# A change to a kernel

A Trainium2 kernel in raw Bass. Each change is traced through the code before it is run; then its result is given, and at the end why.

## The inputs

The reference program's inputs, by name, type and shape:

~~~text
x: float32 [3125, 256]
src: int32 [50000]
dst: int32 [50000]
edge_attr_16: float32 [50000, 16]
edge_attr_3: float32 [50000, 3]
edge_attr_4: float32 [50000, 4]
L0_gnn_W_up0: float32 [64, 64]
L0_gnn_W_up1: float32 [64, 64]
L0_gnn_M1: float32 [16, 64]
L0_gnn_M2: float32 [64, 64]
L0_gnn_M3: float32 [64, 64]
L0_gnn_M4: float32 [64, 256]
L0_gnn_W_lin0: float32 [64, 64]
L0_gnn_W_lin1: float32 [64, 64]
L0_gnn_Wsc0: float32 [64, 64]
L0_gnn_Wsc1: float32 [64, 64]
L0_gnn_Wc0: float32 [64, 5]
L0_gnn_Wc1: float32 [64, 4]
L0_gnn_WB0: float32 [64, 64]
L0_gnn_WB1: float32 [64, 64]
L0_gnn_gamma0: float32 [64]
L0_gnn_beta0: float32 [64]
L0_gnn_gamma1: float32 [64]
L0_ffn_Wr: float32 [256, 8]
L0_ffn_br: float32 [8]
L0_ffn_W1: float32 [8, 256, 256]
L0_ffn_b1: float32 [8, 256]
L0_ffn_g1: float32 [8, 256]
L0_ffn_be1: float32 [8, 256]
L0_ffn_m1: float32 [8, 256]
L0_ffn_v1: float32 [8, 256]
L0_ffn_W2: float32 [8, 256, 256]
L0_ffn_b2: float32 [8, 256]
L0_ffn_g2: float32 [8, 256]
L0_ffn_be2: float32 [8, 256]
L0_ffn_m2: float32 [8, 256]
L0_ffn_v2: float32 [8, 256]
L0_ffn_Wo: float32 [8, 256, 256]
L0_ffn_bo: float32 [8, 256]
L1_gnn_lin_src_w0: float32 [64, 64]
L1_gnn_lin_src_w1: float32 [64, 64]
L1_gnn_lin_dst_w0: float32 [64, 64]
L1_gnn_lin_dst_w1: float32 [64, 64]
L1_gnn_tp1_w00: float32 [64, 64]
L1_gnn_tp1_w11: float32 [64, 64]
L1_gnn_tp1_w01: float32 [64, 64]
L1_gnn_tp1_w10: float32 [64, 64]
L1_gnn_tp2_w00: float32 [64, 64]
L1_gnn_tp2_w11: float32 [64, 64]
L1_gnn_tp2_w01: float32 [64, 64]
L1_gnn_tp2_w10: float32 [64, 64]
L1_gnn_lin_hidden_w0: float32 [64, 64]
L1_gnn_lin_hidden_w1: float32 [64, 64]
L1_gnn_lin_scalar_w: float32 [64, 64]
L1_ffn_Wg: float32 [256, 8]
L1_ffn_bg: float32 [8]
L1_ffn_bias: float32 [8]
L1_ffn_W1: float32 [8, 256, 512]
L1_ffn_b1: float32 [8, 512]
L1_ffn_W2: float32 [8, 512, 256]
L1_ffn_b2: float32 [8, 256]
~~~

## The kernel

This version passes the check below. Parts that the changes do not touch are left out, as marked.

~~~python
from contextlib import ExitStack
import numpy as np
import concourse.bass as bass
from concourse import mybir
F32 = mybir.dt.float32
I32 = mybir.dt.int32
U32 = mybir.dt.uint32
ALU = mybir.AluOpType
ACT = mybir.ActivationFunctionType
AX = mybir.AxisListType.X
N, D, C, E = 3125, 256, 64, 50000
P = 125
# ... lines 13 to 17 left out
GT = 4
# ... lines 19 to 21 left out
R, HID = 16, 64
# ... lines 23 to 39 left out
def bc(ap, n, axis):
    v = ap.unsqueeze(axis)
    shape = list(v.shape)
    shape[axis] = n
    return v.broadcast_to(shape)
def linker(eng, sem):
    def link(ins):
        ins.then_inc(sem, 1)
        eng.wait_ge(sem, 1)
        eng.sem_inc(sem, -1)
# ... lines 50 to 56 left out
class Signals:
# ... lines 58 to 62 left out
    def get(self, phase, name):
        if name not in self.SHARED:
            return self.ctx.enter_context(self.nc.semaphore(f"{phase}_{name}"))
# ... lines 66 to 68 left out
def setup(nc, ctx, I, S):
    def sb(name, shape, dt=F32):
        return ctx.enter_context(nc.sbuf_tensor(name, shape, dt))
    def sem(name):
        return S.signals.get("su", name)
    S.x = sb("x_nodes", [P, NT, D])
    S.ident = sb("ident", [128, 128])
    S.ones = sb("ones", [P, 128])
    S.src = sb("src_idx", [P, ET], I32)
    S.dst = sb("dst_idx", [P, ET], I32)
    S.dstf = sb("dst_float", [P, ET])
    S.put = sb("scatter_idx", [P, ET], I32)
    S.sh0 = sb("edge_sh", [P, ET, 4])
    S.shn = sb("edge_unit", [P, ET, 3])
    S.q = sb("edge_q", [P, ET])
    S.wh = sb("w_hidden", [128, C])
    S.wm = sb("w_main", [128, D])
    S.lsc = sb("w_scalar", [C, C])
    S.wd = sb("w_vector", [128, 2, 128])
    S.before = sb("earlier_mask", [P, P])
    S.dump = sb("dump_row", [P, 1])
    S.table1 = nc.dram_tensor("table1", (N, D), F32, kind="Internal").ap()
    S.table2 = nc.dram_tensor("table2", (N, T2), F32, kind="Internal").ap()
    S.acc = [[nc.dram_tensor(f"acc{l}_{i}", (ACC_ROWS, D), F32, kind="Internal").ap() for i in range(GT)]
             for l in range(2)]
    with ExitStack() as loc:
        def tb(name, shape, dt=F32):
            return loc.enter_context(nc.sbuf_tensor(name, shape, dt))
# ... lines 97 to 110 left out
        loads = [(S.src[:, :], I["src_pt"]), (S.dst[:, :], I["dst_pt"]), (ev[:, :, :], I["ea3"]), (S.sh0[:, :, :], I["ea4"]),
# ... lines 112 to 115 left out
        with nc.Block() as block:
# ... lines 117 to 133 left out
            def _(pool):
# ... lines 135 to 138 left out
                link(nc.gpsimd.memset(S.before[:, :], 1.0))
                link(nc.gpsimd.affine_select(out=S.before[:, :], in_=S.before[:, :], compare_op=ALU.is_gt, fill=0.0,
# ... lines 141 to 143 left out
            def _(dve):
# ... lines 145 to 151 left out
                nc.vector.tensor_copy(S.dump[:, :], dumpi[:, :])
                dve.wait_ge(s_load, 16 * len(loads))
                nc.vector.tensor_copy(S.dstf[:, :], S.dst[:, :])
                link(nc.vector.tensor_tensor(sq[:, :, :], ev[:, :, :], ev[:, :, :], ALU.mult))
                link(nc.vector.tensor_reduce(nrm[:, :], sq[:, :, :], AX, ALU.add))
# ... lines 157 to 162 left out
                link(nc.vector.tensor_tensor(S.shn[:, :, :], ev[:, :, :], bc(nrm[:, :], 3, 2), ALU.mult))
                link(nc.vector.tensor_tensor(sq[:, :, :], S.shn[:, :, :], S.shn[:, :, :], ALU.mult))
                link(nc.vector.tensor_reduce(S.q[:, :], sq[:, :, :], AX, ALU.add))
# ... lines 166 to 211 left out
def normalise(nc, dve, link, x, h, st, s_var, s_std):
    for j in range(CT):
        ins = nc.vector.bn_stats(st[:, j, 0:6], x[:, j, :])
    link(ins)
    for j in range(CT):
        ins = nc.vector.bn_aggr(st[:, j, 6:8], st[:, j, 0:6])
# ... lines 218 to 222 left out
    for j in range(CT):
        ins = nc.vector.tensor_scalar(h[:, j, :], x[:, j, :], st[:, j, 6:7], st[:, j, 8:9], ALU.subtract, ALU.mult)
# ... lines 225 to 232 left out
        ins = nc.tensor.transpose(pst[:, i // 4, (i % 4) * P:(i % 4 + 1) * P], h[:, j, k * 128:(k + 1) * 128],
                                  ident[0:P, 0:P])
# ... lines 235 to 239 left out
        ins = nc.scalar.copy(o, pst[:, i, 0:2 * n * P].rearrange("p (j k e) -> p j k e", j=n, k=2))
# ... lines 241 to 250 left out
def first_nodes(nc, ctx, I, S):
    def sem(name):
        return S.signals.get("fn", name)
    with ExitStack() as loc:
        def tb(name, shape, dt=F32):
            return loc.enter_context(nc.sbuf_tensor(name, shape, dt))
# ... lines 257 to 265 left out
        with nc.Block() as block:
            @block.sync
            def _(sp):
# ... lines 269 to 274 left out
                with sp.Fori(0, CHUNKS) as c:
                    sp.wait_ge(s_upc, 1)
                    sp.sem_inc(s_upc, -1)
                    sp.dma_start(rows[:, bass.ds(c * CT, CT), :], up[:, :, :]).then_inc(s_upd, 16)
# ... lines 279 to 281 left out
            def _(dve):
                link = linker(dve, s_link)
                nc.vector.memset(bd[:, :, :], 0.0).then_inc(s_bz, 1)
                with dve.Fori(0, CHUNKS) as c:
                    normalise(nc, dve, link, S.x[:, bass.ds(c * CT, CT), :], h, st, s_var, s_std).then_inc(s_h, 1)
# ... lines 287 to 304 left out
            def _(act):
                act.sem_inc(s_upg, 1)
                with act.Fori(0, CHUNKS) as c:
# ... lines 308 to 322 left out
                    for b in range(3):
                        v, r = banks(pso, b)
                        ins = nc.scalar.copy(S.skip[:, bass.ds(c * CT + r.start, r.stop - r.start), :], v)
                    ins.then_inc(s_scc, 1)
class Edge:
    def __init__(self, it, c):
        self.g = it * UNROLL + c
        self.slot = c % 2
        self.use = it * (UNROLL // 2) + (c // 2 + 1)
        self.deep = c % UNROLL
        self.deep_use = it + (c // UNROLL + 1)
def edge_buffers(nc, loc, S, name):
    def tb(n, shape, dt=F32):
        return loc.enter_context(nc.sbuf_tensor(f"{name}_{n}", shape, dt))
    def sem(n):
        return S.signals.get(name, n)
    B = Buffers()
    B.take_i = [tb(f"gather_idx{s}", [P, GT], I32) for s in range(UNROLL)]
    B.put_i = [tb(f"scatter_idx{s}", [P, GT], I32) for s in range(2)]
    B.row = [tb(f"dst_row{s}", [128, GE], I32) for s in range(2)]
    B.same = [tb(f"same{s}", [P, GT, P]) for s in range(2)]
    B.msg = [tb(f"msg{s}", [P, GT, D]) for s in range(2)]
    B.sum = [tb(f"sum{s}", [P, GT, D]) for s in range(2)]
    B.got = [sem(f"gathered{s}") for s in range(UNROLL)]
    B.put = [sem(f"scattered{s}") for s in range(2)]
    B.row_in = [sem(f"dst_row_in{s}") for s in range(2)]
    B.row_free = sem("dst_row_free")
    B.idx_ready = sem("gather_index_ready")
    B.got_free = sem("gathered_free")
    B.msg_ready = sem("messages_ready")
    B.msg_free = sem("messages_used")
    B.sum_ps = sem("sums_in_psum")
    B.sum_ps_free = sem("sums_psum_free")
    B.sum_ready = sem("sums_ready")
    B.sum_free = sem("sums_scattered")
    B.put_free = sem("scatter_index_free")
    B.put_ready = sem("scatter_index_ready")
    B.own = sem("act_step")
    B.passed = sem("dma_waits_passed")
    return B
def edge_pool(nc, pool, B, table, got, acc):
    def gather(e):
        pool.wait_ge(B.idx_ready, 1)
        pool.sem_inc(B.idx_ready, -1)
        pool.wait_ge(B.got_free, 1)
        pool.sem_inc(B.got_free, -1)
        for j in range(GT):
            pool.indirect_dma_start(got(e.deep, j), None, table,
                                    bass.IndirectOffsetOnAxis(B.take_i[e.deep][:, j:j + 1], 0)).then_inc(B.got[e.deep], 16)
    def scatter(e, before):
        if before is not None:
            pool.wait_ge(B.put[before.slot], 16 * GT * before.use)
            pool.sem_inc(B.sum_free, 1)
            pool.sem_inc(B.put_free, 1)
        pool.wait_ge(B.put_ready, 1)
        pool.sem_inc(B.put_ready, -1)
        pool.wait_ge(B.sum_ready, 1)
        pool.sem_inc(B.sum_ready, -1)
        for j in range(GT):
            pool.indirect_dma_start(acc[j], bass.IndirectOffsetOnAxis(B.put_i[e.slot][:, j:j + 1], 0),
                                    B.sum[e.slot][:, j, :], None, compute_op=ALU.add).then_inc(B.put[e.slot], 16)
    for c in range(UNROLL):
        gather(Edge(0, c))
    def body(it, c):
        gather(Edge(it, c + 3))
        scatter(Edge(it, c - 1), Edge(it, c - 2) if c > 1 else None)
    for c in range(1, UNROLL + 1):
        body(0, c)
    with pool.Fori(0, PASSES - 1) as it:
        for c in range(1, UNROLL + 1):
            body(it, UNROLL + c)
    for c in range(G - 4, G):
        scatter(Edge(0, c), Edge(0, c - 1))
    for s in range(2):
        pool.wait_ge(B.put[s], 16 * GT * (G // 2))
def load_row(sp, I, B, e):
    sp.wait_ge(B.row_free, 1)
    sp.sem_inc(B.row_free, -1)
    sp.dma_start(B.row[e.slot][:, :], I["dst_row"][:, bass.ds(e.g * GE, GE)].broadcast_to([128, GE])).then_inc(
        B.row_in[e.slot], 16)
def make_same(nc, dve, S, B, e):
    dve.wait_ge(B.msg_free, 1)
    dve.sem_inc(B.msg_free, -1)
    dve.wait_ge(B.row_in[e.slot], 16 * e.use)
    dve.sem_inc(B.passed, 1)
    return nc.vector.tensor_tensor(B.same[e.slot][:, :, :],
                                   B.row[e.slot][0:P, :].rearrange("p (t f) -> p t f", t=GT),
                                   bc(S.dstf[:, bass.ds(e.g * GT, GT)], P, 2), ALU.is_equal)
def target(nc, dve, S, B, e):
    dve.wait_ge(B.put_free, 1)
    dve.sem_inc(B.put_free, -1)
    nc.vector.tensor_copy(B.put_i[e.slot][:, :], S.put[:, bass.ds(e.g * GT, GT)]).then_inc(B.put_ready, 1)
def sum_matmuls(nc, pe, B, e, pss):
    pe.wait_ge(B.msg_ready, 1)
    pe.sem_inc(B.msg_ready, -1)
    pe.wait_ge(B.sum_ps_free, 1)
    pe.sem_inc(B.sum_ps_free, -1)
    for j in range(GT):
# ... lines 421 to 430 stand in the diff
        ins = nc.scalar.copy(B.sum[e.slot][:, 2 * b:2 * b + 2, :],
                             pss[:, b, :].rearrange("p (n d) -> p n d", d=D))
    tell(act, ins, B.own, B.sum_ready, B.sum_ps_free)
def first_edges(nc, ctx, I, S):
    with ExitStack() as loc:
        def tb(name, shape, dt=F32):
            return loc.enter_context(nc.sbuf_tensor(f"e1_{name}", shape, dt))
        def sem(n):
            return S.signals.get("e1", n)
        B = edge_buffers(nc, loc, S, "e1")
        got = [tb(f"got{s}", [P, GT, D]) for s in range(UNROLL)]
        rbf = [tb(f"rbf{s}", [2 * R, HE]) for s in range(2)]
# ... lines 443 to 452 stand in the diff
        M1, M2, M3 = tb("M1", [2 * R, 2, HID]), tb("M2", [2 * HID, 2, HID]), tb("M3", [2 * HID, 2, HID])
        M4 = tb("M4", [2 * HID, D])
        ps_m = [loc.enter_context(nc.psum_tensor(f"e1_psm{i}", [2 * HID, 512], F32)) for i in range(2)]
        ps_w = loc.enter_context(nc.psum_tensor("e1_psw", [P, 2, 512], F32))
        pss = loc.enter_context(nc.psum_tensor("e1_pss", [P, 2, 512], F32))
        s_w, rbf_in = sem("weights"), [sem(f"rbf_in{s}") for s in range(2)]
# ... lines 459 to 464 stand in the diff
            sp.dma_start(rbf[e.slot][:, :], I["rbfT"][:, bass.ds(e.g * HE, HE)]).then_inc(rbf_in[e.slot], 16)
        with nc.Block() as block:
            @block.sync
            def _(sp):
                sp.wait_ge(s_zeroed, 1)
                for h in range(2):
                    for to, n in ((M1, "M1"), (M2, "M2"), (M3, "M3")):
                        k = to.shape[0] // 2
                        sp.dma_start(to[h * k:(h + 1) * k, h, :], I[n]).then_inc(s_w, 16)
                    sp.dma_start(M4[h * HID:(h + 1) * HID, :], I["M4"]).then_inc(s_w, 16)
                load_experts(nc, sp, S, 0)
                with sp.Fori(0, G // UNROLL) as it:
                    for c in range(UNROLL):
                        rbf_load(sp, Edge(it, c))
                        load_row(sp, I, B, Edge(it, c))
            @block.gpsimd
            def _(pool):
                edge_pool(nc, pool, B, S.table1, lambda s, j: got[s][:, j, :], S.acc[0])
            @block.tensor
            def _(pe):
                pe.sem_inc(rbf_free, 2)
                pe.sem_inc(B.msg_free, 2)
                pe.wait_ge(s_w, 16 * 8)
                def mlp1(e):
                    pe.wait_ge(rbf_in[e.slot], 16 * e.use)
                    pe.sem_inc(B.passed, 1)
                    nc.tensor.matmul(ps_m[0][:, 0:HE], M1[:, :, :].rearrange("p a b -> p (a b)"), rbf[e.slot][:, :], start=True, stop=True).then_inc(s_m, 1)
                def mlp(w, i):
                    pe.wait_ge(s_r, 1)
                    pe.sem_inc(s_r, -1)
                    nc.tensor.matmul(ps_m[1][:, 0:HE], w[:, :, :].rearrange("p a b -> p (a b)"), r[i][:, :], start=True, stop=True).then_inc(s_m, 1)
                def tpw(e):
                    pe.wait_ge(s_r, 1)
                    pe.sem_inc(s_r, -1)
                    pe.wait_ge(wp_free, 1)
                    pe.sem_inc(wp_free, -1)
                    for j in range(GT):
                        half = slice(j // 2 * HID, (j // 2 + 1) * HID)
                        ins = nc.tensor.matmul(ps_w[:, j // 2, (j % 2) * D:(j % 2 + 1) * D],
                                               r[2][half, (j % 2) * P:(j % 2 + 1) * P], M4[half, :], start=True, stop=True)
                    ins.then_inc(s_wp, 1)
                def body(it, c, sums=True):
                    mlp1(Edge(it, c + 1))
                    tpw(Edge(it, c))
                    mlp(M2, 0)
                    if sums:
                        sum_matmuls(nc, pe, B, Edge(it, c - 1), pss)
                    mlp(M3, 1)
                mlp1(Edge(0, 0))
                mlp(M2, 0)
                mlp(M3, 1)
                body(0, 0, False)
                with pe.Fori(0, PASSES) as it:
                    for c in range(1, UNROLL + 1):
                        body(it, c)
                body(0, G - 3)
                body(0, G - 2)
                last = Edge(0, G - 1)
                tpw(last)
                sum_matmuls(nc, pe, B, Edge(0, G - 2), pss)
                sum_matmuls(nc, pe, B, last, pss)
            @block.scalar
            def _(act):
                act.sem_inc(B.sum_free, 2)
                act.sem_inc(wp_free, 1)
                act.sem_inc(B.sum_ps_free, 1)
                def silu(i):
                    act.wait_ge(s_m, 1)
                    act.sem_inc(s_m, -1)
                    nc.scalar.activation(r[i][:, :], ps_m[min(i, 1)][:, 0:HE], ACT.Silu).then_inc(s_r, 1)
                    if i == 0:
                        act.sem_inc(rbf_free, 1)
                def tpw(e):
                    act.wait_ge(s_wp, 1)
                    act.sem_inc(s_wp, -1)
                    act.wait_ge(w_free, 1)
                    act.sem_inc(w_free, -1)
                    for j in range(GT):
                        v = ps_w[:, j // 2, (j % 2) * D:(j % 2 + 1) * D]
                        nc.scalar.activation(w[e.slot][:, j, 0:2 * C], v[:, 0:2 * C], ACT.Copy,
                                             scale=S.sh0[:, bass.ds(e.g * GT + j, 1), 0:1].rearrange("p a b -> p (a b)"))
                    for b in range(2):
# ... lines 547 to 556 stand in the diff
                        sums(Edge(it, c - 1))
                    silu(2)
                silu(0)
                silu(1)
                silu(2)
                body(0, 0, False)
                with act.Fori(0, PASSES) as it:
                    for c in range(1, UNROLL + 1):
                        body(it, c)
# ... lines 566 to 571 stand in the diff
            @block.vector
            def _(dve):
                link = linker(dve, s_link)
                nc.vector.memset(M1[:, :, :], 0.0)
                nc.vector.memset(M2[:, :, :], 0.0)
                link(nc.vector.memset(M3[:, :, :], 0.0))
                dve.sem_inc(s_zeroed, 1)
                dve.sem_inc(B.row_free, 2)
                dve.sem_inc(B.got_free, UNROLL)
                dve.sem_inc(B.put_free, 2)
                dve.sem_inc(w_free, 2)
# ... lines 583 to 598 stand in the diff
                    dve.wait_ge(w_ready, 1)
                    dve.sem_inc(w_ready, -1)
# ... lines 601 to 645 stand in the diff
                        body(it, c)
                body(0, G - 3, more=False)
                body(0, G - 2, more=False)
                body(0, G - 1, more=False, same=False)
                target(nc, dve, S, B, Edge(0, G - 1))
def load_sums(sp, acc, to, s_in, c):
    for i in range(GT):
        rows = acc[i][0:N, :].rearrange("(p t) d -> p t d", t=NT)
        sp.dma_start(to[:, i, :, :], rows[:, bass.ds(c * CT, CT), :]).then_inc(s_in, 16)
def last_nodes(nc, ctx, I, S):
    def sem(name):
        return S.signals.get("ln", name)
    with ExitStack() as loc:
        def tb(name, shape, dt=F32):
            return loc.enter_context(nc.sbuf_tensor("ln_" + name, shape, dt))
        a4 = tb("acc", [P, GT, CT, D])
        hT = tb("hT", [128, 2, CN])
        A, Bm, sq = tb("A", [P, CT, D]), tb("B", [P, CT, D]), tb("sq", [P, CT, 3, C])
        vv, a2, t1, t2, t3 = (tb(n, [P, CT, C]) for n in ("vv", "a2", "t1", "t2", "t3"))
        big = tb("squares", [P, NT, D])
        bd = tb("bd", [128, 4, 128])
        wc0, wc1 = tb("wc0", [P, 5, C]), tb("wc1", [P, 4, C])
        gam = tb("gam", [P, 3, C])
        mu = tb("mu", [P, C])
        var = tb("var", [P, 2, C])
        fac = tb("fac", [P, 4, C])
        pst = loc.enter_context(nc.psum_tensor("ln_pst", [128, 3, 512], F32))
        pso = loc.enter_context(nc.psum_tensor("ln_pso", [P, 3, 512], F32))
        pstat = loc.enter_context(nc.psum_tensor("ln_pstat", [128, 2, 512], F32))
        (s_bz, s_w, s_in, s_a4free, s_h, s_t, s_hT, s_A, s_Ac, s_B, s_t2, s_o, s_od, s_link, s_st, s_sq, s_var, s_std, s_cent,
         s_pass) = (sem(n) for n in (
             "bd_zero", "weights", "acc_in", "acc_free", "sum_ready", "turned", "hT_ready", "A_in_psum", "A_ready", "B_ready",
             "B_turned", "out_in_psum", "out_used", "dve_step", "stat_in_psum", "squares_ready", "variance", "deviation",
             "centred", "dma_waits_passed"))
        with nc.Block() as block:
            @block.sync
            def _(sp):
                for to, fr in ((wc0, I["Wc0r"]), (wc1, I["Wc1r"]), (gam, I["gam"])):
                    sp.dma_start(to[:, :, :].rearrange("p a b -> p (a b)"), fr.broadcast_to([P, fr.shape[1]])).then_inc(s_w, 16)
                sp.wait_ge(s_bz, 1)
                sp.sem_inc(s_bz, -1)
                for i, (a, b) in enumerate(((I["Wlin0"], I["Wlin1"]), (I["Wlin1"], I["Wlin1"]), (I["WB0"], I["WB1"]), (I["WB1"], I["WB1"]))):
                    sp.dma_start(bd[0:C, i, 0:C], a).then_inc(s_w, 16)
                    sp.dma_start(bd[C:128, i, C:128], b).then_inc(s_w, 16)
                with sp.Fori(0, CHUNKS) as c:
                    sp.wait_ge(s_a4free, 1)
                    sp.sem_inc(s_a4free, -1)
                    load_sums(sp, S.acc[0], a4, s_in, c)
            @block.vector
            def _(dve):
                link = linker(dve, s_link)
                nc.vector.memset(bd[:, :, :], 0.0).then_inc(s_bz, 1)
                dve.sem_inc(s_a4free, 1)
                dve.wait_ge(s_w, 16 * 11)
                TT, TS = nc.vector.tensor_tensor, nc.vector.tensor_scalar
                def w(t, i):
                    return bc(t[:, i, :], CT, 1)
                with dve.Fori(0, CHUNKS) as c:
                    dve.wait_ge(s_in, 16 * GT * c + 16 * GT)
                    dve.sem_inc(s_pass, 1)
                    TT(a4[:, 0, :, :], a4[:, 0, :, :], a4[:, 1, :, :], ALU.add)
                    link(TT(a4[:, 2, :, :], a4[:, 2, :, :], a4[:, 3, :, :], ALU.add))
                    TT(a4[:, 0, :, :], a4[:, 0, :, :], a4[:, 2, :, :], ALU.add).then_inc(s_h, 1)
# ... lines 709 to 731 left out
                    TT(Bm[:, :, C:D].rearrange("p t (k c) -> p t k c", k=3), A1, bc(t2[:, :, :], 3, 2), ALU.mult).then_inc(s_B, 1)
                    dve.wait_ge(s_o, 1)
                    dve.sem_inc(s_o, -1)
                    for b in range(3):
                        v, r = banks(pso, b)
                        k = S.skip[:, bass.ds(c * CT + r.start, r.stop - r.start), :]
# ... lines 738 to 742 left out
                TT(S.skip[:, :, 0:C], S.skip[:, :, 0:C], bc(mu[:, :], NT, 1), ALU.subtract).then_inc(s_cent, 1)
# ... lines 744 to 757 left out
                link(TT(S.skip[:, :, :], S.skip[:, :, :], bc(fac[:, :, :].rearrange("p a b -> p (a b)"), NT, 1), ALU.mult))
                link(TT(S.x[:, :, :], S.x[:, :, :], S.skip[:, :, :], ALU.add))
                link(TT(S.x[:, :, 0:C], S.x[:, :, 0:C], bc(gam[:, 1, :], NT, 1), ALU.add))
# ... lines 761 to 806 left out
def mixture(nc, ctx, I, S, layer, out=None):
# ... lines 808 to 810 left out
    def sem(name):
        return S.signals.get(pre, name)
    with ExitStack() as loc:
        def tb(name, shape, dt=F32):
            return loc.enter_context(nc.sbuf_tensor(pre + name, shape, dt))
# ... lines 816 to 843 left out
        with nc.Block() as block:
            @block.sync
            def _(sp):
                for to, fr in smalls:
                    sp.dma_start(to, fr).then_inc(s_w, 16)
                if layer:
# ... lines 850 to 854 left out
                    with sp.Fori(0, CHUNKS) as c:
                        sp.wait_ge(s_x, 1)
                        sp.sem_inc(s_x, -1)
                        sp.dma_start(rows[:, bass.ds(c * CT, CT), :], S.x[:, bass.ds(c * CT, CT), :]).then_inc(s_out, 16)
# ... lines 859 to 863 left out
            def _(dve):
# ... lines 865 to 869 left out
                if layer == 0:
# ... lines 871 to 873 left out
                    TT(bn[:, 1, :, :], bn[:, 1, :, :], bn[:, 3, :, :], ALU.subtract)
# ... lines 875 to 882 left out
                with dve.Fori(0, CHUNKS) as c:
                    x = S.x[:, bass.ds(c * CT, CT), :]
# ... lines 885 to 895 left out
                    link(TT(lg[:, :, :], psg.rearrange("p (t e) -> p t e", e=NEXP), bc(br[:, 0, :], CT, 1), ALU.add))
                    if layer == 0:
                        link(nc.vector.tensor_reduce(s1[:, :, 0], lg[:, :, :], AX, ALU.max))
                        TT(lg[:, :, :], lg[:, :, :], bc(s1[:, :, 0], NEXP, 2), ALU.subtract).then_inc(s_lg, 1)
                        dve.wait_ge(s_ex, 1)
                        dve.sem_inc(s_ex, -1)
                        link(nc.vector.tensor_reduce(s1[:, :, 1], ex[:, :, :], AX, ALU.add))
                        link(nc.vector.reciprocal(s1[:, :, 1], s1[:, :, 1]))
                        TT(wg[:, :, :], ex[:, :, :], bc(s1[:, :, 1], NEXP, 2), ALU.mult).then_inc(s_wg, 1)
                    else:
# ... lines 906 to 912 left out
                        TT(s1[:, :, 0], m8[:, :, 1], m8[:, :, 0], ALU.subtract).then_inc(s_lg, 1)
# ... lines 914 to 925 left out
                    for b in range(3):
                        v, r = banks(pso, b)
                        xk = S.x[:, bass.ds(c * CT + r.start, r.stop - r.start), :]
# ... lines 929 to 931 left out
                    for e in range(NEXP):
                        dve.wait_ge(s_o, 1)
                        dve.sem_inc(s_o, -1)
                        for j in range(CT):
                            xk = S.x[:, bass.ds(c * CT + j, 1), :].rearrange("p a d -> p (a d)")
# ... lines 937 to 1061 left out
def second_nodes(nc, ctx, I, S):
    def sem(name):
        return S.signals.get("sn", name)
    with ExitStack() as loc:
        def tb(name, shape, dt=F32):
            return loc.enter_context(nc.sbuf_tensor("sn_" + name, shape, dt))
# ... lines 1068 to 1070 left out
        s_link, s_var, s_std, s_h, s_t, s_hT, s_d, s_row, s_tab, s_rowfree = (sem(n) for n in (
            "dve_step", "variance", "deviation", "h_ready", "turned", "hT_ready", "vectors_in_psum", "row_ready", "table",
            "row_free"))
        with nc.Block() as block:
            @block.sync
            def _(sp):
                rows = S.table2.rearrange("(p t) d -> p t d", t=NT)
                with sp.Fori(0, CHUNKS) as c:
                    sp.wait_ge(s_row, 1)
                    sp.sem_inc(s_row, -1)
                    sp.dma_start(rows[:, bass.ds(c * CT, CT), :], row[:, :, :]).then_inc(s_tab, 16)
# ... lines 1082 to 1084 left out
            def _(dve):
                link = linker(dve, s_link)
                dve.sem_inc(s_rowfree, 1)
                with dve.Fori(0, CHUNKS) as c:
                    x = S.x[:, bass.ds(c * CT, CT), :]
# ... lines 1090 to 1121 left out
def second_edges(nc, ctx, I, S):
    with ExitStack() as loc:
        def tb(name, shape, dt=F32):
            return loc.enter_context(nc.sbuf_tensor(f"e2_{name}", shape, dt))
        def sem(n):
            return S.signals.get("e2", n)
        B = edge_buffers(nc, loc, S, "e2")
# ... lines 1129 to 1131 left out
        cs = [tb(f"c{s}", [P, GT, D]) for s in range(2)]
        ex = tb("exp", [P, GT, C])
        mx, nm, Z, ez, az = (tb(n, [P, GT]) for n in ("max", "neg_max", "Z", "ez", "az"))
        shz = tb("shz", [P, GT, 3])
        t = tb("t", [P, GT, C])
        prod = tb("prod", [P, GT, 3, C])
# ... lines 1138 to 1140 left out
        pss = loc.enter_context(nc.psum_tensor("e2_pss", [P, 2, 512], F32))
        (y_ready, yx_ps, yx_ready, h_ps, relu_ready, c_ps, c_ps_free, c_ready, c_free, nm_ready, e_ready, az_ready, dz_ready,
# ... lines 1143 to 1145 left out
        with nc.Block() as block:
# ... lines 1147 to 1156 left out
            def _(pe):
# ... lines 1158 to 1173 left out
                                         start=True, stop=True)
                    pe.wait_ge(relu_ready, 1)
                    pe.sem_inc(relu_ready, -1)
                    for j in range(GT):
                        o = (j % 2) * D
                        nc.tensor.matmul(p_c[:, j // 2, o + 3 * C:o + D], yx[:, j * P:(j + 1) * P], S.wm[:, 3 * C:D],
                                         start=True, stop=False)
                        ins = nc.tensor.matmul(p_c[:, j // 2, o + 3 * C:o + D], rl[:, j * P:(j + 1) * P], S.lsc[:, :],
                                               start=False, stop=True)
                    ins.then_inc(c_ps, 1)
                def body(it, c, sums=True):
                    if sums:
                        sum_matmuls(nc, pe, B, Edge(it, c - 1), pss)
                    turn_in(Edge(it, c + 2))
                    main(Edge(it, c + 2))
                for c in range(2):
                    turn_in(Edge(0, c))
                    main(Edge(0, c))
                body(0, 0, False)
                with pe.Fori(0, PASSES) as it:
                    for c in range(1, UNROLL + 1):
                        body(it, c)
                body(0, G - 3)
                for c in range(G - 3, G):
                    sum_matmuls(nc, pe, B, Edge(0, c), pss)
            @block.scalar
            def _(act):
                act.sem_inc(B.sum_free, 2)
                act.sem_inc(B.sum_ps_free, 1)
                act.sem_inc(c_ps_free, 1)
                def yx_copy():
                    act.wait_ge(yx_ps, 1)
                    act.sem_inc(yx_ps, -1)
                    nc.scalar.copy(yx[:, :], p_t[:, 0:GE]).then_inc(yx_ready, 1)
                def relu():
                    act.wait_ge(h_ps, 1)
                    act.sem_inc(h_ps, -1)
                    nc.scalar.activation(rl[:, :], p_h[:, 0:GE], ACT.Relu).then_inc(relu_ready, 1)
                def c_copy(e):
                    act.wait_ge(c_ps, 1)
                    act.sem_inc(c_ps, -1)
                    act.wait_ge(c_free, 1)
                    act.sem_inc(c_free, -1)
                    for b in range(2):
                        ins = nc.scalar.copy(cs[e.slot][:, 2 * b:2 * b + 2, :], p_c[:, b, :].rearrange("p (n d) -> p n d", d=D))
                    tell(act, ins, B.own, c_ready, c_ps_free)
                def exps(e):
                    act.wait_ge(nm_ready, 1)
                    act.sem_inc(nm_ready, -1)
                    nc.scalar.activation(ez[:, :], nm[:, :], ACT.Exp)
                    for j in range(GT):
                        ins = nc.scalar.activation(ex[:, j, :], cs[e.slot][:, j, 3 * C:D], ACT.Exp, bias=nm[:, j:j + 1],
                                                   accum_out=Z[:, j:j + 1])
                    ins.then_inc(e_ready, 1)
                def vectors(e):
                    act.wait_ge(az_ready, 1)
                    act.sem_inc(az_ready, -1)
                    for j in range(GT):
                        ins = nc.scalar.activation(B.msg[e.slot][:, j, C:D], got[e.deep][:, j, C + D:C + T2], ACT.Copy,
                                                   scale=az[:, j:j + 1])
                    ins.then_inc(dz_ready, 1)
                def body(it, c, sums=True, ahead=2):
                    exps(Edge(it, c))
# ... lines 1237 to 1242 stand in the diff
                        sum_copy(nc, act, B, Edge(it, c - 1), pss)
                    if ahead > 1:
                        relu()
                yx_copy()
                relu()
                c_copy(Edge(0, 0))
                yx_copy()
                relu()
                body(0, 0, False)
                with act.Fori(0, PASSES) as it:
                    for c in range(1, UNROLL + 1):
                        body(it, c)
# ... lines 1255 to 1260 stand in the diff
                link = linker(dve, s_link)
                TT, TS, STT = nc.vector.tensor_tensor, nc.vector.tensor_scalar, nc.vector.scalar_tensor_tensor
                dve.sem_inc(B.row_free, 2)
                dve.sem_inc(B.got_free, UNROLL)
                dve.sem_inc(B.put_free, 2)
                dve.sem_inc(c_free, 2)
                def col(a, e, j):
                    return a[:, bass.ds(e.g * GT + j, 1)]
                def index(e):
                    nc.vector.tensor_copy(B.take_i[e.deep][:, :], S.src[:, bass.ds(e.g * GT, GT)]).then_inc(B.idx_ready, 1)
                def products(e):
                    dve.wait_ge(B.got[e.deep], 16 * GT * e.deep_use)
# ... lines 1273 to 1285 stand in the diff
                    for j in range(GT):
                        ins = STT(out=t[:, j, :], in0=v[:, j, 2 * C:3 * C], scalar=col(S.q, e, j), in1=v[:, j, 0:C],
                                  op0=ALU.mult, op1=ALU.add)
                    link(ins)
                    if ahead > 1:
                        TT(y, prod[:, :, 0, :], prod[:, :, 1, :], ALU.add)
                    if more:
                        index(Edge(it, c + 3))
                    dve.wait_ge(e_ready, 1)
                    dve.sem_inc(e_ready, -1)
                    link(STT(out=Z[:, :], in0=ez[:, :], scalar=float(3 * C), in1=Z[:, :], op0=ALU.mult, op1=ALU.add))
                    if ahead > 1:
                        TT(y, y, prod[:, :, 2, :], ALU.add).then_inc(y_ready, 1)
                    link(nc.vector.reciprocal(Z[:, :], Z[:, :]))
                    link(TT(az[:, :], ez[:, :], Z[:, :], ALU.mult))
                    dve.sem_inc(az_ready, 1)
                    TT(shz[:, :, :], S.shn[:, bass.ds(e.g * GT, GT), :], bc(az[:, :], 3, 2), ALU.mult)
                    for j in range(GT):
                        ins = STT(out=m[:, j, 0:C], in0=t[:, j, :], scalar=Z[:, j:j + 1], in1=ex[:, j, :], op0=ALU.mult, op1=ALU.mult)
                    link(ins)
                    link(TT(prod[:, :, :, :], bc(v[:, :, C:2 * C], 3, 2), bc(shz[:, :, :], C, 3), ALU.mult))
                    dve.sem_inc(c_free, 1)
                    if not first:
                        target(nc, dve, S, B, Edge(it, c - 1))
# ... lines 1310 to 1319 stand in the diff
                    y = got[c][:, :, 0:C]
                    link(products(Edge(0, c)))
# ... lines 1322 to 1329 stand in the diff
                        body(it, c)
                body(0, G - 3, more=False)
                body(0, G - 2, more=False, ahead=1)
                body(0, G - 1, more=False, ahead=0)
                target(nc, dve, S, B, Edge(0, G - 1))
def expert_weights(nc, ctx, S, layer, shapes, arrays):
    S.mw[layer] = [ctx.enter_context(nc.sbuf_tensor(f"mw{layer}_{i}", s, F32)) for i, s in enumerate(shapes)]
    S.mw_loads[layer] = [(t[:, :, :, :].rearrange("p e k h -> p (e k) h"), a.rearrange("e (k p) h -> p (e k) h", p=128))
                         for t, a in zip(S.mw[layer], arrays)]
def load_experts(nc, sp, S, layer):
    for to, fr in S.mw_loads[layer]:
        sp.dma_start(to, fr).then_inc(S.s_mw[layer], 16)
def program(nc, I, out):
    S = State()
    with ExitStack() as ctx:
        S.signals = Signals(nc, ctx)
        for layer in range(2):
            S.s_mw[layer] = ctx.enter_context(nc.semaphore(f"experts{layer}_in"))
        S.mw_in = {0: [(S.s_mw[0], 48)], 1: [(S.s_mw[1], 32)]}
        setup(nc, ctx, I, S)
        with ExitStack() as experts:
            expert_weights(nc, experts, S, 0, [[128, NEXP, 2, H1]] * 3, [I["eW1"], I["eW2"], I["eWo"]])
            with ExitStack() as skips:
                S.skip = skips.enter_context(nc.sbuf_tensor("skip", [P, NT, D], F32))
                first_nodes(nc, ctx, I, S)
                first_edges(nc, ctx, I, S)
                last_nodes(nc, ctx, I, S)
            mixture(nc, ctx, I, S, 0)
        with ExitStack() as experts:
            expert_weights(nc, experts, S, 1, [[128, NEXP, 2, H2], [128, NEXP, 4, D]], [I["fW1"], I["fW2"]])
            second_nodes(nc, ctx, I, S)
            second_edges(nc, ctx, I, S)
            mixture(nc, ctx, I, S, 1, out)
def planar(a, axis):
    a = np.moveaxis(np.asarray(a), axis, -1)
    v = a[..., C:].reshape(a.shape[:-1] + (C, 3))
    v = np.swapaxes(v, -1, -2).reshape(a.shape[:-1] + (3 * C,))
    return np.ascontiguousarray(np.moveaxis(np.concatenate([a[..., :C], v], axis=-1), -1, axis))
def kernel(**inputs):
    import concourse.bacc as bacc
    from concourse.bass_utils import run_bass_kernel_spmd as run
    a = {k: np.asarray(v) for k, v in inputs.items()}
    g0, g1, f0, f1 = "L0_gnn_", "L1_gnn_", "L0_ffn_", "L1_ffn_"
    def tiled(v):
        return np.swapaxes(v.reshape((ET, P) + v.shape[1:]), 0, 1)
    def columns(v):
        return v.reshape(-1, 128).T
    m4 = a[g0 + "M4"].reshape(HID, 4, C)
    arrays = {
        "x": planar(a["x"], 1),
        "src_pt": tiled(a["src"]), "dst_pt": tiled(a["dst"]), "dst_row": a["dst"].reshape(1, E),
        "ea3": tiled(a["edge_attr_3"]), "ea4": tiled(a["edge_attr_4"]),
        "rbfT": a["edge_attr_16"].T.reshape(R, G, 2, HE).transpose(2, 0, 1, 3).reshape(2 * R, G * HE),
        "M1": a[g0 + "M1"], "M2": a[g0 + "M2"], "M3": a[g0 + "M3"],
        "M4": np.concatenate([m4[:, 0], m4[:, 2], m4[:, 1], m4[:, 3]], axis=1),
        "Wup0": a[g0 + "W_up0"], "Wup1": a[g0 + "W_up1"], "Wsc0": a[g0 + "Wsc0"], "Wsc1": a[g0 + "Wsc1"],
        "Wlin0": a[g0 + "W_lin0"], "Wlin1": a[g0 + "W_lin1"], "WB0": a[g0 + "WB0"], "WB1": a[g0 + "WB1"],
        "Wc0r": a[g0 + "Wc0"].T.reshape(1, 5 * C), "Wc1r": a[g0 + "Wc1"].T.reshape(1, 4 * C),
        "gam": np.concatenate([a[g0 + "gamma0"], a[g0 + "beta0"], a[g0 + "gamma1"]]).reshape(1, 3 * C),
        "lsc": a[g1 + "lin_scalar_w"],
        "Wr": planar(a[f0 + "Wr"], 0), "br": a[f0 + "br"].reshape(1, NEXP), "bo": planar(a[f0 + "bo"], 1),
        "bn": np.stack([np.stack([columns(a[f0 + n + s]) for s in "12"], 1) for n in ("g", "b", "be", "m", "v")], 1),
        "eW1": planar(a[f0 + "W1"], 1), "eW2": a[f0 + "W2"], "eWo": planar(a[f0 + "Wo"], 2),
# ... lines 1393 to 1406 left out
    I = {name: given(name, v) for name, v in arrays.items()}
# ... lines 1408 to 1412 left out
~~~

## The check

Each version is built for the chip and then run in the instruction-level simulator with its race detector on. The run must end, and the outputs must be finite and agree with the reference within bounds. A version can fail by a data race, a semaphore race, a deadlock, NaN or inf, wrong values, a read of memory that it has not written, or a refusal by the build. The simulator fills memory that was never written with NaN and refuses most reads of bytes that still belong to an earlier tile.

## Change 1, to the kernel above

~~~diff
--- before.py
+++ after.py
@@ -421,10 +421,11 @@
         ins = nc.tensor.matmul(pss[:, j // 2, (j % 2) * D:(j % 2 + 1) * D], B.same[e.slot][:, j, :],
                                B.msg[e.slot][:, j, :], start=True, stop=True)
     ins.then_inc(B.sum_ps, 1)
-def sum_copy(nc, act, B, e, pss):
+def sums_done(act, B):
     act.wait_ge(B.sum_ps, 1)
     act.sem_inc(B.sum_ps, -1)
     act.sem_inc(B.msg_free, 1)
+def sum_copy(nc, act, B, e, pss):
     act.wait_ge(B.sum_free, 1)
     act.sem_inc(B.sum_free, -1)
     for b in range(2):
@@ -443,10 +444,12 @@
         r = [tb(f"r{i}", [2 * HID, HE]) for i in range(3)]
         w = [tb(f"tpw{s}", [P, GT, D]) for s in range(2)]
         prod = tb("prod", [P, GT, 3, C])
+        ash = tb("ash", [P, GT, 3, C])
         q = tb("q", [P, GT, C])
         q3 = tb("q3", [P, GT, C])
         a = tb("a", [P, GT, C])
         count = tb("count", [P, GT])
+        repeat = tb("repeat", [P, GT, P])
         junk = tb("junk", [P, GT, P])
         putf = tb("putf", [P, GT])
         sh3 = tb("sh3", [P, ET, 3])
@@ -459,6 +462,7 @@
         rbf_free, s_m, s_r, s_wp, wp_free, w_ready, w_free = (sem(n) for n in (
             "rbf_free", "hidden_in_psum", "hidden_ready", "tpw_in_psum", "tpw_psum_free", "tpw_ready", "tpw_free"))
         s_link, s_zeroed = sem("dve_step"), sem("blocks_zeroed")
+        repeat_ready, count_ready = sem("repeats_ready"), sem("counts_ready")
         def rbf_load(sp, e):
             sp.wait_ge(rbf_free, 1)
             sp.sem_inc(rbf_free, -1)
@@ -547,10 +551,18 @@
                         v = ps_w[:, b, :].rearrange("p (n d) -> p n d", d=D)
                         ins = nc.scalar.copy(w[e.slot][:, 2 * b:2 * b + 2, 2 * C:D], v[:, :, 2 * C:D])
                     tell(act, ins, B.own, w_ready, wp_free)
+                def counts():
+                    act.wait_ge(repeat_ready, 1)
+                    act.sem_inc(repeat_ready, -1)
+                    for j in range(GT):
+                        ins = nc.scalar.activation(junk[:, j, :], repeat[:, j, :], ACT.Copy, accum_out=count[:, j:j + 1])
+                    ins.then_inc(count_ready, 1)
                 def sums(e):
+                    sums_done(act, B)
                     sum_copy(nc, act, B, e, pss)
                 def body(it, c, do_sums=True):
                     silu(0)
+                    counts()
                     tpw(Edge(it, c))
                     silu(1)
                     if do_sums:
@@ -566,6 +578,7 @@
                 body(0, G - 3)
                 body(0, G - 2)
                 last = Edge(0, G - 1)
+                counts()
                 tpw(last)
                 sums(Edge(0, G - 2))
                 sums(last)
@@ -583,16 +596,13 @@
                 link(nc.vector.tensor_scalar(sh3[:, :, :], S.sh0[:, :, 1:4], 1.0 / SQ3, None, ALU.mult))
                 def index(e):
                     nc.vector.tensor_copy(B.take_i[e.deep][:, :], S.src[:, bass.ds(e.g * GT, GT)]).then_inc(B.idx_ready, 1)
-                def repeats():
-                    return nc.vector.tensor_reduce(count[:, :], junk[:, :, :], AX, ALU.add)
                 def body(it, c, more=True, first=False, same=True):
                     TT = nc.vector.tensor_tensor
                     e, n = Edge(it, c), Edge(it, c + 1)
                     x, m, v = got[e.deep], B.msg[e.slot], w[e.slot]
                     xv = x[:, :, C:D].rearrange("p t (k c) -> p t k c", k=3)
                     mv = m[:, :, C:D].rearrange("p t (k c) -> p t k c", k=3)
-                    if same:
-                        dst = S.dstf[:, bass.ds(n.g * GT, GT)]
+                    dst = S.dstf[:, bass.ds(e.g * GT, GT)]
                     dve.wait_ge(B.got[e.deep], 16 * GT * e.deep_use)
                     dve.sem_inc(B.passed, 1)
                     TT(prod[:, :, :, :], xv, bc(sh3[:, bass.ds(e.g * GT, GT), :], C, 3), ALU.mult)
@@ -601,45 +611,39 @@
                     link(TT(m[:, :, 0:C], x[:, :, 0:C], v[:, :, 0:C], ALU.mult))
                     TT(q[:, :, :], prod[:, :, 0, :], prod[:, :, 1, :], ALU.add)
                     TT(a[:, :, :], x[:, :, 0:C], v[:, :, 2 * C:3 * C], ALU.mult)
+                    dve.wait_ge(count_ready, 1)
+                    dve.sem_inc(count_ready, -1)
+                    nc.vector.scalar_tensor_tensor(out=putf[:, :], in0=count[:, :], scalar=0.5, in1=putf[:, :],
+                                                   op0=ALU.is_gt, op1=ALU.mult)
                     link(TT(mv, xv, bc(v[:, :, C:2 * C], 3, 2), ALU.mult))
                     dve.sem_inc(B.got_free, 1)
+                    TT(S.put[:, bass.ds(e.g * GT, GT)], putf[:, :], dst, ALU.add)
                     ins = TT(q[:, :, :], q[:, :, :], prod[:, :, 2, :], ALU.add)
                     if same:
                         ins = make_same(nc, dve, S, B, n)
                     link(ins)
-                    TT(q3[:, :, :], q[:, :, :], v[:, :, 3 * C:D], ALU.mult)
-                    ins = TT(prod[:, :, :, :], bc(a[:, :, :], 3, 2), bc(S.sh0[:, bass.ds(e.g * GT, GT), 1:4], C, 3), ALU.mult)
                     if same:
                         dve.sem_inc(B.row_free, 1)
-                        TT(junk[:, :, :], B.same[n.slot][:, :, :], bc(S.before[:, :], GT, 1), ALU.mult)
-                        ins = nc.vector.tensor_scalar(putf[:, :], dst, S.dump[:, 0:1], -1.0, ALU.subtract, ALU.mult)
-                    link(ins)
+                        repeats(n)
+                    TT(q3[:, :, :], q[:, :, :], v[:, :, 3 * C:D], ALU.mult)
+                    link(TT(ash[:, :, :, :], bc(a[:, :, :], 3, 2), bc(S.sh0[:, bass.ds(e.g * GT, GT), 1:4], C, 3), ALU.mult))
                     dve.sem_inc(w_free, 1)
-                    TT(m[:, :, 0:C], m[:, :, 0:C], q3[:, :, :], ALU.add)
-                    link(TT(mv, mv, prod[:, :, :, :], ALU.add))
-                    dve.sem_inc(B.msg_ready, 1)
                     if more:
                         index(Edge(it, c + 3))
-                    if same:
-                        link(repeats())
-                        link(nc.vector.scalar_tensor_tensor(out=putf[:, :], in0=count[:, :], scalar=0.5, in1=putf[:, :],
-                                                            op0=ALU.is_gt, op1=ALU.mult))
-                        link(TT(S.put[:, bass.ds(n.g * GT, GT)], putf[:, :], dst, ALU.add))
                     if not first:
                         target(nc, dve, S, B, Edge(it, c - 1))
-                def prepare(e):
-                    dst = S.dstf[:, bass.ds(e.g * GT, GT)]
-                    link(make_same(nc, dve, S, B, e))
-                    dve.sem_inc(B.row_free, 1)
-                    nc.vector.tensor_scalar(putf[:, :], dst, S.dump[:, 0:1], -1.0, ALU.subtract, ALU.mult)
-                    link(nc.vector.tensor_tensor(junk[:, :, :], B.same[e.slot][:, :, :], bc(S.before[:, :], GT, 1), ALU.mult))
-                    link(repeats())
-                    link(nc.vector.scalar_tensor_tensor(out=putf[:, :], in0=count[:, :], scalar=0.5, in1=putf[:, :],
-                                                        op0=ALU.is_gt, op1=ALU.mult))
-                    link(nc.vector.tensor_tensor(S.put[:, bass.ds(e.g * GT, GT)], putf[:, :], dst, ALU.add))
+                    TT(m[:, :, 0:C], m[:, :, 0:C], q3[:, :, :], ALU.add)
+                    TT(mv, mv, ash[:, :, :, :], ALU.add).then_inc(B.msg_ready, 1)
+                def repeats(e):
+                    nc.vector.tensor_scalar(putf[:, :], S.dstf[:, bass.ds(e.g * GT, GT)], S.dump[:, 0:1], -1.0,
+                                            ALU.subtract, ALU.mult)
+                    nc.vector.tensor_tensor(repeat[:, :, :], B.same[e.slot][:, :, :], bc(S.before[:, :], GT, 1),
+                                            ALU.mult).then_inc(repeat_ready, 1)
                 for c in range(3):
                     index(Edge(0, c))
-                prepare(Edge(0, 0))
+                link(make_same(nc, dve, S, B, Edge(0, 0)))
+                dve.sem_inc(B.row_free, 1)
+                repeats(Edge(0, 0))
                 body(0, 0, first=True)
                 with dve.Fori(0, PASSES) as it:
                     for c in range(1, UNROLL + 1):
@@ -1237,6 +1241,8 @@
                     vectors(Edge(it, c))
                     if ahead > 1:
                         yx_copy()
+                    if sums:
+                        sums_done(act, B)
                     if ahead > 0:
                         c_copy(Edge(it, c + 1))
                     if sums:
@@ -1255,6 +1261,7 @@
                 body(0, G - 3)
                 body(0, G - 2, ahead=1)
                 body(0, G - 1, ahead=0)
+                sums_done(act, B)
                 sum_copy(nc, act, B, Edge(0, G - 1), pss)
             @block.vector
             def _(dve):
@@ -1273,13 +1280,14 @@
                     dve.sem_inc(B.passed, 1)
                     return TT(prod[:, :, :, :], got[e.deep][:, :, 2 * C:5 * C].rearrange("p t (k c) -> p t k c", k=3),
                               bc(S.shn[:, bass.ds(e.g * GT, GT), :], C, 3), ALU.mult)
+                def maximum(e):
+                    dve.wait_ge(c_ready, 1)
+                    dve.sem_inc(c_ready, -1)
+                    return nc.vector.tensor_reduce(mx[:, :], cs[e.slot][:, :, 3 * C:D], AX, ALU.max)
                 def body(it, c, more=True, first=False, ahead=2):
                     e, n, nn = Edge(it, c), Edge(it, c + 1), Edge(it, c + 2)
                     v, m, y = cs[e.slot], B.msg[e.slot], got[nn.deep][:, :, 0:C]
                     mv = m[:, :, C:D].rearrange("p t (k c) -> p t k c", k=3)
-                    dve.wait_ge(c_ready, 1)
-                    dve.sem_inc(c_ready, -1)
-                    link(nc.vector.tensor_reduce(mx[:, :], v[:, :, 3 * C:D], AX, ALU.max))
                     TS(nm[:, :], mx[:, :], -1.0, 0.0, ALU.mult, ALU.min).then_inc(nm_ready, 1)
                     if ahead > 1:
                         products(nn)
@@ -1310,10 +1318,10 @@
                     dve.wait_ge(dz_ready, 1)
                     dve.sem_inc(dz_ready, -1)
                     dve.sem_inc(B.got_free, 1)
-                    link(TT(mv, mv, prod[:, :, :, :], ALU.add))
-                    dve.sem_inc(B.msg_ready, 1)
+                    TT(mv, mv, prod[:, :, :, :], ALU.add).then_inc(B.msg_ready, 1)
                     if ahead > 0:
                         make_same(nc, dve, S, B, n).then_inc(B.row_free, 1)
+                        link(maximum(n))
                 for c in range(3):
                     index(Edge(0, c))
                 for c in range(2):
@@ -1322,8 +1330,8 @@
                     link(TT(y, prod[:, :, 0, :], prod[:, :, 1, :], ALU.add))
                     link(TT(y, y, prod[:, :, 2, :], ALU.add))
                     dve.sem_inc(y_ready, 1)
-                link(make_same(nc, dve, S, B, Edge(0, 0)))
-                dve.sem_inc(B.row_free, 1)
+                make_same(nc, dve, S, B, Edge(0, 0)).then_inc(B.row_free, 1)
+                link(maximum(Edge(0, 0)))
                 body(0, 0, first=True)
                 with dve.Fori(0, PASSES) as it:
                     for c in range(1, UNROLL + 1):
~~~

### Trace

1. Hunks in order.
 - `sum_copy` is split: `sums_done` takes `B.sum_ps` and gives `B.msg_free`; `sum_copy` keeps `sum_free`, the PSUM copy and `tell`.
 - first_edges gains tiles `ash` [P,GT,3,C] and `repeat` [P,GT,P].
 - It gains semaphores `repeat_ready` and `count_ready`.
 - ScalarE gains `counts()`, writing `junk` and `count`, called in each body and once before the last `tpw`.
 - The VectorE body forms `S.put` for `e` instead of `n`, uses `ash` for the second product, moves `target` and `index` ahead of the final adds, and attaches `msg_ready` to the last add.
 - The prelude calls `make_same`, then `repeats`.
 - second_edges: ScalarE calls `sums_done` before `c_copy`; VectorE's maximum moves from the body's start to the end of the preceding body; `msg_ready` is attached to the add.

2. Space. `ash` adds 4·3·64·4 = 3072 bytes and `repeat` adds 4·125·4 = 2000. With NT=25, ET=400 and GE=500 (HE=250), setup tiles come to about 48.9 KB, `skip` to 25.6 KB, edge buffers to 24.5 KB and the old first_edges tiles to 45.1 KB, about 144 KB. Experts are 3·NEXP·2·H1·4, and H1 is 256 by the shapes. NEXP is left out; at 8 this is 49.2 KB, for about 198.3 KB with the new tiles. The Trainium skill's SBUF page leaves about 208 KiB, which is 213 KB. That total is not within 5 KiB of the limit. Two more semaphores are small, although the full count is left out.

3. Operands of `counts`: `activation(junk[:, j, :], repeat[:, j, :], ACT.Copy, accum_out=count[:, j:j + 1])`. All are fp32 in SBUF on 125 partitions. Does the accumulator start fresh? The existing `accum_out=Z[:, j:j + 1]` receives a Z left as a reciprocal by the previous edge, with no clear in the printed body, so each activation overwrites. The sum of at most 125 zeros and ones is exact, and the skill's activation tables page says the accumulator adds the fp32 results along the free dim.

4. Handshake by count. `repeats` runs for edge 0 in the prelude and for `n` in bodies 0..G-2, so G times. `counts()` runs in bodies 0..G-2 and once before `tpw(last)`, so G times. `count_ready` is waited once in each of the G VectorE bodies. All agree. In body 0, count 0 comes from the prelude's repeat; in body 50, from `repeats(n)` of body 49; in body G-1, from body G-2, matched by the extra `counts()`.

5. Can buffers be overwritten early? `repeat` for edge 1 is written after VectorE passed `dve.wait_ge(count_ready, 1)` for edge 0, signalled by the fourth activation, so ScalarE has read all slices. `count` for edge 1 is written after `repeat_ready`, which follows `link(ins)` covering the `scalar_tensor_tensor` that read count 0. `repeat_ready` and `count_ready` alternate strictly, so neither increment overtakes the other side's decrement.

6. `putf`. The `tensor_scalar` that fills it has no link. Its reader comes after `count_ready`, which follows `repeat_ready` on the later `tensor_tensor`; in a steady trip `link(TT(ash...))` also lies between. The in-place update is followed by `link(TT(mv, ...))`, then by `TT(S.put..., putf, dst)`. That add is covered by the next `link(ins)`, before `repeats(n)` rewrites `putf`. In body G-1, `same` is false, but `link(ins)` on the q add still closes it before the final `target`.

7. Is `S.put` there when `target` reads it? Body c writes columns of e=c; `target(Edge(it, c - 1))` reads columns written and linked in body c-1. The closing `target(G-1)` reads columns of body G-1. The value is still (count > 0.5)·(dump − dst) + dst.

8. Message arithmetic. `q` is linked before `q3` reads it; `q3` and `ash` are both covered by `link(TT(ash...))` before the final adds. `prod` is now last read by the q additions, linked before the next body overwrites it. `w_free` rises after the link that covers every read of `v`, including `v[:, :, 3 * C:D]`. `got_free` still follows the link after the last x read. The next `ash` write comes behind several links, so the unlinked final add is finished.

9. `msg_ready` on `TT(mv, mv, ash...)`: the preceding scalar part add is on the same VectorE queue. Can the signal precede that add? The skill's PSUM page calls the VectorE queue strict FIFO, and its VectorE page says the next op waits for the pipeline to empty. The pair has no read-after-write between them, the case that page warns about. Earlier `link` calls on only the last of several instructions rest on the same order.

10. Deadlock in first_edges. ScalarE body c waits `repeat_ready` for c, made in VectorE body c-1 after `make_same(c)`. With two initial `msg_free`, that needs `sums_done` up to c-2, performed in ScalarE body c-1, earlier in its stream. It also needs w(c-1), from ScalarE body c-1. The row load for c needs make_same(c-2). No link points forward.

11. `target(c-1)` now precedes `msg_ready(c)`. Does it wait for something that needs that message? Its `put_free` requires scatter(c-2) to see scatter(c-3) completed. That needs sum(c-3), target(c-3), index(c+2) and got_free through body c-2, all from earlier bodies. For c=1 the initial two suffice. It closes without message c.

12. second_edges ScalarE. `sums_done(c-1)` now waits before `c_copy(c+1)`. TensorE body c issues `sum_matmuls(c-1)` ahead of `turn_in(c+2)`, and ScalarE has already received that turn's `yx_ps` before the wait. In body G-2 (`ahead=1`) there is no yx: sums(G-3) needs relu(G-1), c_copy(G-2) and sum_copy(G-4), all in ScalarE body G-3, and message G-3. In body G-1, sums(G-2) needs sum_copy(G-3), from body G-2. Calls total G, the final explicit pair included. PSUM is read only after `sums_done`, and `sum_ps_free` still follows the copy.

13. second_edges VectorE. The old order was make_same(n), then the maximum at the next body's start; the new order is the same. Calls are edge 0 plus bodies 0..G-2, G against G `c_copy` calls. `make_same(c+1)` needs sums_done(c-1), which sits behind vectors(c) and yx_copy(c+2), both fed earlier in VectorE body c. `link(maximum(n))` covers the unlinked `TT(mv, mv, prod...)`, before `products(nn)` rewrites `prod`, and covers `make_same` before TensorE uses it through a later `msg_ready`. `mx` is rewritten only after many links behind its reader.

14. Weighing. No fault was found. The riskiest new access is VectorE's read of `count` written by ScalarE, closed by `dve.wait_ge(count_ready, 1)`; the next risk is the earlier `sums_done` wait, closed by TensorE's order of sums before `turn_in`. What remains open is the unseen semaphore total and builder rules for a Copy with an accumulator. The forecast is a pass.

Verdict before the run: it passes the check (chance of passing: 86 in 100).

### Result

The version passed the check.

## Why change 1 passed

A near version failed with a data race:

~~~text
RaceCondition: Single-core race (core 0)
WRITE(e1_prod) without proper synchronization with prior op READ(e1_prod) which is DVE instruction #144, but this WRITE is only synchronized with DVE instructions through #141.
Prior Instruction I-1719 : DVE TensorTensor out=[dt.float32@e1_msg0_set+64:[[1024, 125], [256, 4], [1, 192]]] in=[dt.float32@e1_msg0_set+64:[[1024, 125], [256, 4], [1, 192]], dt.float32@e1_prod_set:[[768, 125], [1, 768]]] op=AluOpType.add  update:S[e1_messages_ready]++1
[cut]
~~~

From that version to this one:

~~~diff
--- before.py
+++ after.py
@@ -445,4 +445,5 @@
         w = [tb(f"tpw{s}", [P, GT, D]) for s in range(2)]
         prod = tb("prod", [P, GT, 3, C])
+        ash = tb("ash", [P, GT, 3, C])
         q = tb("q", [P, GT, C])
         q3 = tb("q3", [P, GT, C])
@@ -626,5 +627,5 @@
                         repeats(n)
                     TT(q3[:, :, :], q[:, :, :], v[:, :, 3 * C:D], ALU.mult)
-                    link(TT(prod[:, :, :, :], bc(a[:, :, :], 3, 2), bc(S.sh0[:, bass.ds(e.g * GT, GT), 1:4], C, 3), ALU.mult))
+                    link(TT(ash[:, :, :, :], bc(a[:, :, :], 3, 2), bc(S.sh0[:, bass.ds(e.g * GT, GT), 1:4], C, 3), ALU.mult))
                     dve.sem_inc(w_free, 1)
                     if more:
@@ -633,5 +634,5 @@
                         target(nc, dve, S, B, Edge(it, c - 1))
                     TT(m[:, :, 0:C], m[:, :, 0:C], q3[:, :, :], ALU.add)
-                    TT(mv, mv, prod[:, :, :, :], ALU.add).then_inc(B.msg_ready, 1)
+                    TT(mv, mv, ash[:, :, :, :], ALU.add).then_inc(B.msg_ready, 1)
                 def repeats(e):
                     nc.vector.tensor_scalar(putf[:, :], S.dstf[:, bass.ds(e.g * GT, GT)], S.dump[:, 0:1], -1.0,
~~~

The place most easily broken is the final add in first_edges. The kernel before the change ended it with `link(TT(mv, mv, prod[:, :, :, :], ALU.add))`. The change replaces that with `.then_inc(B.msg_ready, 1)`, which TensorE consumes and on which VectorE never waits. The next body begins with `TT(prod[:, :, :, :], xv, ...)`.

In the passing version the unlinked add reads `ash`. `prod` is last read by `ins = TT(q[:, :, :], q[:, :, :], prod[:, :, 2, :], ALU.add)`, and the `link(ins)` below it closes that read. The next write of `ash` comes only after several links in the next body.

The near version kept the second product in `prod`. Its message names the write to e1_prod and the prior read as DVE instruction #144, an add on e1_msg0 that updates e1_messages_ready, ordered only through #141. The instructions after the last link in the first body are the index copy, the scalar add and the final add, so #141 is likely the linked product.

The deciding rule behind the message: a VectorE write needs a wait or an explicit drain covering the earlier VectorE read of the same bytes. In second_edges `link(maximum(n))` supplies it for the unlinked add on `prod`.

The trace in hindsight. The forecast was right. Step 8 decided it: "`prod` is now last read by the q additions", linked before the next write, with `ash` closed by later links. Step 13 closes the same hazard in second_edges.

Step 9 leaves out a qualification where it cites the VectorE page for "the next op waits for the pipeline to empty": that page adds that an op which is not held starts earlier, so the step rests on the strict FIFO queue and on the earlier `link` calls that it names.

Step 14's "The riskiest new access is VectorE's read of `count`" is a judgement that no run here refutes, but the near run failed on reuse of `prod`, a risk that the step does not weigh.

Step 2 rested on a guessed NEXP and a left-out semaphore total. The pass settles space, semaphores and the Copy accumulator for the build and simulator; a chip run is not run.

To carry over. When a linked VectorE instruction becomes one that only signals another engine, list every buffer that it and the unlinked VectorE instructions before it read or write, and find the VectorE wait or explicit drain that now stands before each one's next conflicting use. If there is none, no explicit drain or barrier stands there either, and VectorE itself makes that next write, as with `prod` here, the reuse races.
